# A change to a kernel

A Trainium2 kernel in raw Bass. Each change is traced through the code before it is run; then its result is given, and at the end why.

## The inputs

From the reference program:

~~~python
kernel_name = 'mk_macaron_d2_jaxref_r8_e0b0c8'
~~~

The reference program's inputs, by name, type and shape:

~~~text
L0_attn_x: float32 [4, 512, 128]
L0_attn_wq: float32 [128, 128]
L0_attn_wk: float32 [128, 128]
L0_attn_wv: float32 [128, 128]
L0_attn_out_w: float32 [128, 128]
L0_attn_out_b: float32 [128]
L0_ffn_q_node_w: float32 [15, 128]
L0_ffn_q_node_b: float32 [15]
L0_ffn_q_w1: float32 [16, 128, 64]
L0_ffn_q_b1: float32 [16, 64]
L0_ffn_q_w2: float32 [16, 64, 128]
L0_ffn_q_b2: float32 [16, 128]
L0_ffn_k_node_w: float32 [15, 128]
L0_ffn_k_node_b: float32 [15]
L0_ffn_k_w1: float32 [16, 128, 64]
L0_ffn_k_b1: float32 [16, 64]
L0_ffn_k_w2: float32 [16, 64, 128]
L0_ffn_k_b2: float32 [16, 128]
L0_ffn_v_node_w: float32 [15, 128]
L0_ffn_v_node_b: float32 [15]
L0_ffn_v_w1: float32 [16, 128, 64]
L0_ffn_v_b1: float32 [16, 64]
L0_ffn_v_w2: float32 [16, 64, 128]
L0_ffn_v_b2: float32 [16, 128]
L1_attn_norm_w: float32 [128]
L1_attn_W_in: float32 [128, 512]
L1_attn_conv_w: float32 [256, 4]
L1_attn_conv_b: float32 [256]
L1_attn_W_x: float32 [256, 96]
L1_attn_W_dt: float32 [64, 256]
L1_attn_b_dt: float32 [256]
L1_attn_A_log: float32 [256, 16]
L1_attn_D: float32 [256]
L1_attn_W_out: float32 [256, 128]
L1_ffn_gate_w: float32 [8, 128]
L1_ffn_gate_bias: float32 [8]
L1_ffn_w1: float32 [8, 256, 128]
L1_ffn_w2: float32 [8, 128, 256]
L1_ffn_w3: float32 [8, 256, 128]
L1_ffn_sw1: float32 [256, 128]
L1_ffn_sw2: float32 [128, 256]
L1_ffn_sw3: float32 [256, 128]
~~~

## The kernel

This version passes the check below. Parts that the changes do not touch are left out, as marked.

~~~python
from contextlib import ExitStack
import numpy as np
import concourse.bass as bass
from concourse import mybir
F32 = mybir.dt.float32
F32R = mybir.dt.float32r
BF16 = mybir.dt.bfloat16
ALU = mybir.AluOpType
ACT = mybir.ActivationFunctionType
AX_X = mybir.AxisListType.X
P = 128
T = 512
NT = T // P
BATCHES = 4
PAIRS = BATCHES // 2
LEAVES, LEAF_W, TREES = 16, 64, 3
M1 = LEAVES * LEAF_W // P
STEPS = TREES * M1
EXPERTS, MLPS = 8, 9
MSTEPS = MLPS * 2
MLP_ORDER = [EXPERTS] + list(range(EXPERTS))
HEADS, DH, SLOTS = 16, 8, 6
NSTATE, NHALF = 16, 2
C_RING, C_LOADS = 3, 8
EPS = 1e-5
LEAF_SCALE = float(np.float32(1.0) / np.sqrt(P).astype(np.float32))
HALF_ROOT = float(np.sqrt(np.float32(0.5)))
HEAD_SCALE = float(1.0 / np.sqrt(np.float32(DH)))
LAYERS = ["ffn", "mha", "ffn", "moe", "mamba", "moe"]
UNITS = [(kind, slot) for _ in range(PAIRS) for kind in LAYERS for slot in range(2)]
# ... lines 31 to 51 left out
    for step in range(2 * NS2):
# ... lines 53 to 113 left out
    def __init__(self, sem, kind, per, step=1):
        self.sem, self.kind, self.per, self.step = sem, kind, per, step
        self.made = 0
    def by(self, instruction):
        self.made += 1
        instruction.then_inc(self.sem, self.step)
    def at(self, k, i):
        assert 0 <= k * self.per + i < self.per * COUNT[self.kind]
        return (k * self.per + i + 1) * self.step
    def whole(self):
        assert self.made == self.per * COUNT[self.kind], (self.made, self.per, self.kind)
def program(nc, A, out):
    with ExitStack() as ctx:
        def sb(name, shape, dt=F32, stack=ctx):
            return stack.enter_context(nc.sbuf_tensor(name, shape, dt))
        def sem(name):
            return ctx.enter_context(nc.semaphore(name))
        bank = ctx.enter_context(nc.psum_tensor("bank", [P, 8, T], F32))
# ... lines 132 to 136 left out
        win = [sb(f"win_{s}", [P, 4, P], F32R) for s in "hl"]
# ... lines 138 to 147 left out
        wx = sb("wx", [P, NHALF, 96])
        wdt = sb("wdt", [64, NHALF, P])
        wout = sb("wout", [P, NHALF, P])
# ... lines 151 to 153 left out
        conv_w = col[:, 5:13].rearrange("p (m c) -> p m c", m=NHALF)
        conv_b, b_dt, d_skip = col[:, 13:15], col[:, 15:17], col[:, 17:19]
# ... lines 156 to 158 left out
        ident = sb("ident", [P, P])
# ... lines 160 to 244 left out
        def q_of(h):
            return a_qs[h // 8][:, h % 8 // 2, :]
        def k_of(h):
            return a_ks[h // 8][:, h % 8, :]
# ... lines 249 to 271 stand in the diff
        max_dram = nc.dram_tensor("max_dram", [QUADS, 12, T], BF16, kind="Internal").ap()
        signals = []
        def sig(name, kind, per, step=1):
            signals.append(Signal(sem(name), kind, per, step))
            return signals[-1]
# ... lines 277 to 296 left out
        t_sc = sig("t_sc", "ffn", 1)
        t_bit = sig("t_bit", "ffn", 1)
        t_cnt = sig("t_cnt", "ffn", TREES)
        t_sel = sig("t_sel", "ffn", TREES)
        e_log = sig("e_log", "moe", 1)
        e_sub = sig("e_sub", "moe", 1)
        e_exp = sig("e_exp", "moe", NT)
        e_prt = sig("e_prt", "moe", 1)
# ... lines 305 to 335 left out
        m_hs = sig("m_hs", "moe", MSTEPS)
        m_s2 = sig("m_s2", "moe", MSTEPS)
        m_y = sig("m_y", "moe", 1)
        m_ytr = sig("m_ytr", "moe", 1)
        m_res = sig("m_res", "moe", 1)
# ... lines 341 to 346 left out
        a_fill = sig("a_fill", "pair", 5)
# ... lines 348 to 353 left out
        a_rld = sig("a_rld", "pair", 1, 16)
# ... lines 355 to 365 left out
        a_otr = sig("a_otr", "mha", 4)
        a_norm = sig("a_norm", "mha", 4)
        a_ctr = sig("a_ctr", "mha", 1)
# ... lines 369 to 375 stand in the diff
        n_sil = sig("n_sil", "mamba", 4)
        n_xdb = sig("n_xdb", "mamba", 1)
        n_dtc = sig("n_dtc", "mamba", 1)
# ... lines 379 to 388 left out
        n_poss = sig("n_poss", "mamba", 2)
        n_b0 = sig("n_b0", "mamba", 1, 16)
        n_db0 = sig("n_db0", "mamba", 2)
        n_dts = sig("n_dts", "mamba", 2)
        n_dtxs = sig("n_dtxs", "mamba", 2)
        n_dxt = sig("n_dxt", "mamba", 1)
        n_sxs = sig("n_sxs", "mamba", NSTATE - 1)
        n_das = sig("n_das", "mamba", 2 * NSTATE)
        n_dbs = sig("n_dbs", "mamba", 2 * NSTATE - 2)
        n_scan = sig("n_scan", "mamba", 2 * NSTATE)
        n_hcs = sig("n_hcs", "mamba", 2 * NSTATE)
        n_ya = sig("n_ya", "mamba", 2 * NSTATE)
        n_y = sig("n_y", "mamba", 2)
        n_o = sig("n_o", "mamba", 1)
# ... lines 403 to 409 stand in the diff
            return UNITS[u - 1] == ("mha", 1)
        def ffn_lag(u):
            return FFN_LAG if UNITS[u][1] == 1 else 3 * after_heads(u)
        def norms(u):
            return 2 if UNITS[u][0] == "mamba" else 1
        def scaled_by_act(u):
            return u > 0 and UNITS[u - 1][0] == "mamba"
# ... lines 417 to 424 left out
        def batch_of(u):
            return 2 * (u // PER_PAIR) + UNITS[u][1]
        def smalls(eng):
            eng.wait_ge(small_in, 16 * NSMALL)
# ... lines 429 to 434 stand in the diff
            return (4, 5, 2, 3)[i % 4] if i < RING_OF_4 else 4 + i % 2
        def flat(ap):
            return ap.rearrange("p a b -> p (a b)")
# ... lines 438 to 440 left out
        def _(sp):
            def load(dst, src, signal):
                return sp.dma_start(dst, src).then_inc(signal, 16)
# ... lines 444 to 448 left out
            def head_rows(k, side):
                sp.wait_ge(a_prt.sem, a_prt.at(k, 3 * side + 2))
                if k % 2 == 1:
                    for n in range(2):
                        sp.wait_ge(a_ldq[n].sem, a_ldq[n].at(k - 1, 0))
                        sp.wait_ge(a_ldk[n].sem, a_ldk[n].at(k - 1, 1))
                for slot, n, part in PART_RUNS:
                    for odd in range(2):
# ... lines 457 to 459 left out
                        a_wr.by(sp.dma_start(dst.rearrange("(c d) h t -> (d h) c t", c=n), src))
            def half_queries(k, n):
                sp.wait_ge(a_wr.sem, a_wr.at(k, 5))
                pairs = slice(4 * n, 4 * n + 4)
                a_ldq[n].by(sp.dma_start(a_qs[n][:], stack_dram[0].rearrange("o r h t -> (o r) h t")[:, pairs]))
            def half_keys(k, n):
                sp.wait_ge(a_wr.sem, a_wr.at(k, 11))
                pairs = slice(4 * n, 4 * n + 4)
                for odd in range(2):
                    a_ldk[n].by(sp.dma_start(a_ks[n][64 * odd:64 * odd + 64, odd::2], stack_dram[1, odd][:, pairs]))
            def state_rows(k):
                sp.wait_ge(n_crs.sem, n_crs.at(k, 0))
                n_cwr.by(sp.dma_start(c_dram, n_crow[64:96]))
                sp.wait_ge(n_cwr.sem, n_cwr.at(k, 0))
                n_b0.by(sp.dma_start(n_brow, c_dram[0:1].to_broadcast([P, T])))
                for j in range(C_LOADS):
                    if j == 2:
                        sp.wait_ge(n_db0.sem, n_db0.at(k, 1))
                    if j >= C_RING:
                        sp.wait_ge(n_hcs.sem, n_hcs.at(k, 4 * (j - C_RING) + 3))
                    n_cld[j % C_RING].by(sp.dma_start(n_cs[:, j % C_RING],
                                                      c_dram[NSTATE + 2 * j:NSTATE + 2 * j + 2].unsqueeze(0).to_broadcast([P, 2, T])))
            def combine_rows(k, p):
                sp.wait_ge(e_row.sem, e_row.at(k, 0))
                m_cwr.by(sp.dma_start(comb_dram[p], comb[p]))
                sp.wait_ge(m_cwr.sem, m_cwr.at(k, 0))
                for n in range(EXPERTS // 2):
                    if n == 0 and UNITS[UNITS_OF_EXPERTS[k] - 1][0] == "mamba":
                        sp.wait_ge(n_hcs.sem, n_hcs.at(kth[UNITS_OF_EXPERTS[k] - 1], 2 * NSTATE - 1))
                    if p == 0 and n == 3:
                        sp.wait_ge(unit_done, done_before(UNITS_OF_EXPERTS[k]))
                    m_cld[n].by(sp.dma_start(m_c[p][n],
                                             comb_dram[p, 2 * n:2 * n + 2].unsqueeze(0).to_broadcast([P, 2, T])))
            batch(0)
            for dst, name in ((col, "col"), (ident, "ident"), (tree, "tree")):
# ... lines 495 to 497 left out
            load(stage_b[:], A["bias"], bias_in)
# ... lines 499 to 504 left out
            small = [(t[:], name) for t, name in ((owT, "owT"), (wx, "wx"), (wdt, "wdt"), (wout, "wout"),
# ... lines 506 to 515 left out
            for n, what in enumerate(SPLITS):
                if n >= 2:
                    sp.wait_ge(w_lo.sem, w_lo.at(0, n - 2))
                src = A[what] if isinstance(what, str) else A["mw"][:, what * MW1:(what + 1) * MW1]
                w_in[n % 2].by(sp.dma_start(split_src(n), src))
            for u, (kind, p) in enumerate(UNITS):
                k = kth[u]
                if kind == "mha":
                    if p == 0:
                        sp.wait_ge(unit_done, done_before(u))
                        half_queries(k, 1)
                        half_keys(k, 1)
                    for quad in range(QUADS):
                        if p == 0 and quad == 3:
                            sp.wait_ge(a_s2.sem, a_s2.at(k, NS2 // 2 - 1))
                            half_queries(k + 1, 0)
                            half_keys(k + 1, 0)
                        sp.wait_ge(a_mok.sem, a_mok.at(k, quad))
                        if p == 1:
                            sp.wait_ge(a_mld[quad].sem, a_mld[quad].at(k - 1, 1))
                        a_mwr.by(sp.dma_start(max_dram[quad], a_mT))
                        sp.wait_ge(a_mwr.sem, a_mwr.at(k, quad))
# ... lines 538 to 543 left out
                        if p == 1 and quad == 0:
                            sp.wait_ge(a_s2.sem, a_s2.at(k - 1, NS2 - 1))
                            half_queries(k, 1)
                            half_keys(k, 1)
                if kind == "ffn" and u + 1 < NU and UNITS[u + 1][0] == "mha":
# ... lines 549 to 551 left out
                    if k == 0:
                        sp.wait_ge(rows_in, 64)
                        sp.wait_ge(w_lo.sem, w_lo.at(0, len(SPLITS) - 1))
# ... lines 555 to 561 left out
                if kind == "moe" and u % PER_PAIR >= PER_PAIR - 2:
                    if p == 1:
                        for n in range(2):
                            sp.wait_ge(m_res.sem, m_res.at(k - 1 + n, 0))
                            b = batch_of(u - 1 + n)
                            load(out[b].rearrange("t p d -> p t d"), X[:, b], x_out)
            sp.wait_ge(x_out, 16 * BATCHES)
        @block.gpsimd
        def _(pool):
# ... lines 571 to 594 left out
            def hand_over(u, i):
                if u + 1 < NU:
                    prologue(u + 1, stage_at(POOL_STAGES, i, UNITS[u + 1][0], UNITS[u][0]))
            def blank(pair, n):
                for odd in range(2):
                    other = a_ks[n][64 * (1 - odd):64 * (1 - odd) + 64, odd::2]
                    a_fill.by(nc.gpsimd.memset(other.bitcast(F32), 0.0))
                    pool.wait_ge(a_fill.sem, a_fill.at(pair, 2 * n + odd))
# ... lines 603 to 610 left out
            for u, (kind, p) in enumerate(UNITS):
                k = kth[u]
                if kind == "ffn":
                    prologue(u + 1, "guess")
                    if u + 1 < NU and UNITS[u + 1][0] == "mha":
# ... lines 616 to 618 left out
                        blank(kth[u + 1] // 2, 0)
                if kind == "moe":
                    for i in range(MSTEPS):
                        hand_over(u, i - MOE_LAG * p)
                if kind == "mha":
# ... lines 624 to 629 left out
                        if p == 1:
                            pool.wait_ge(a_pv.sem, a_pv.at(k - 1, (11, 15)[n]))
                        a_vok.by(nc.gpsimd.tensor_copy(
                            a_v[:, :, heads, 0:DH], a_vs[:].rearrange("p t (h d) -> p t h d", d=DH)[:, :, heads]))
# ... lines 634 to 642 stand in the diff
                        if i % 4 == 0:
                            pool.wait_ge(n_cld[j % C_RING].sem, n_cld[j % C_RING].at(k, j // C_RING))
                        if i >= 4:
                            pool.wait_ge(n_ya.sem, n_ya.at(k, i - 4))
                        n_hcs.by(nc.gpsimd.tensor_tensor(n_hc[:, i % 4, :], n_h[:, i % 4, :],
                                                         n_cs[:, j % C_RING, i // 2 % 2, :], ALU.mult))
                        if i % 2 == 1:
                            hand_over(u, i // 2)
                unit_end(pool, u)
        @block.scalar
        def _(act):
            def bias_part(first, src):
                b_hi.by(act.activation(parts_b[first:P], src[first:P], ACT.Copy))
            def tree_split(t, which):
                act.wait_ge(fw_in[2 * t + which], 16)
                fw_hi.by(act.activation(fw_part(t, which, 0), stage_fw[:, t, which, :], ACT.Copy))
# ... lines 659 to 664 left out
            r_hi.by(act.activation(rw[0][:], stage_rw, ACT.Copy))
# ... lines 666 to 670 left out
            def prologue(u, stage):
                if u == NU:
                    return
                kind, p = UNITS[u]
                k = kth[u]
                if stage == "norm":
                    act.wait_ge(g_off.sem, g_off.at(kth[u - 1], 0))
                    for t in range(NT):
                        ins = act.activation(xm[p][:, t, :] if kind == "mamba" else xn[:, p, t, :], X[:, batch_of(u), t, :],
                                             ACT.Identity, bias=shift[:, t:t + 1],
                                             scale=rstd[:, norms(u) - 1, t:t + 1])
                    g_xn.by(ins)
                if stage == "high":
                    act.wait_ge(g_tr.sem, g_tr.at(u, 0))
                    g_xh.by(act.activation(xT[0][:, p, :], bank[:, 7, :], ACT.Copy,
                                           scale=norm_w if kind == "mamba" else 1.0))
# ... lines 687 to 699 left out
            def ffn(u, k):
# ... lines 701 to 743 left out
            def probs(k, qt):
# ... lines 745 to 747 left out
                f_prob.by(act.activation(f_p[:, qt % 2, :], bank[:, 5, :], ACT.Exp, bias=f_s[:, 1, qt:qt + 1],
                                         scale=LEAF_SCALE, accum_out=f_s[:, 2, qt:qt + 1]))
# ... lines 750 to 753 left out
            def moe(u, k):
                p = UNITS[u][1]
                for i in range(MSTEPS + 1):
                    if i < MSTEPS:
# ... lines 758 to 760 left out
                        elif i >= 2:
                            act.wait_ge(m_hs.sem, m_hs.at(k, i - 2))
                        m_silu.by(act.activation(m_sl[:, i % 2, :], bank[:, i % 2, :], ACT.Silu))
                    hand_over(u, i - MOE_LAG * p)
                act.wait_ge(m_s2.sem, m_s2.at(k, MSTEPS - 1))
                m_y.by(act.activation(m_yT[:], bank[:, 6, :], ACT.Copy))
            def mha(u, k):
# ... lines 768 to 772 left out
                for s_ in range(NS2):
# ... lines 774 to 784 left out
                    if s_ >= HEAD_LAG[p] + 5 and s_ >= 1:
                        hand_over(u, s_ - HEAD_LAG[p])
                if p == 1:
                    heads_out(k - 1, 2 * QUADS - 1)
            def head_job(k, job, n):
                b = job_bank(HEADS_JOBS.index((job, k % 2, n)))
                if job == "turn":
# ... lines 792 to 794 left out
                    a_mok.by(act.activation(a_mT, bank[0:12, b, 0:T // 2].bitcast(BF16), ACT.Copy))
                if job == "vals":
# ... lines 797 to 799 left out
                    a_vst.by(act.activation(flat(a_vs[:]), bank[:, b, :], ACT.Copy))
                if job == "ctr":
                    act.wait_ge(a_ctr.sem, a_ctr.at(k, 0))
                    a_cok.by(act.activation(a_o[:], bank[:, b, :], ACT.Copy))
            def heads_out(k, quad):
                act.wait_ge(a_pv.sem, a_pv.at(k, NT * quad + NT - 1))
                if quad == QUADS:
                    act.wait_ge(a_out.sem, a_out.at(k, 0))
                elif quad >= 1:
# ... lines 809 to 827 stand in the diff
                for m in range(2):
                    act.wait_ge(n_dtp.sem, n_dtp.at(k, m))
                    n_abss.by(act.activation(n_abs[:, m, :], bank[:, m, :], ACT.Abs, bias=b_dt[:, m:m + 1]))
                act.wait_ge(n_abss.sem, n_abss.at(k, 1))
                n_us.by(act.activation(n_u, n_abs, ACT.Exp, scale=-1.0))
                act.wait_ge(n_us.sem, n_us.at(k, 0))
                for m in range(2):
                    n_lns.by(act.activation(n_ln[:, m], n_u[:, m], ACT.Ln, bias=1.0))
                    n_sqs.by(act.activation(n_sq[:, m], n_u[:, m], ACT.Square, scale=HALF_ROOT))
                for i in range(2):
                    act.wait_ge(n_dts.sem, n_dts.at(k, i))
                    decays(k, i)
# ... lines 840 to 846 stand in the diff
            def decays(k, i):
                if i >= 4:
# ... lines 849 to 859 stand in the diff
                    prologue(u + 1, stage_at(ACT_STAGES, i, UNITS[u + 1][0], UNITS[u][0]))
            for stage in ACT_STAGES.values():
                prologue(0, stage)
# ... lines 863 to 865 left out
            for u, (kind, p) in enumerate(UNITS):
                {"ffn": ffn, "moe": moe, "mha": mha, "mamba": mamba}[kind](u, kth[u])
                unit_end(act, u)
        @block.vector
        def _(dve):
            V = nc.vector
            def bias_rest(first, src, n):
                dve.wait_ge(b_hi.sem, b_hi.at(0, n))
                b_lo.by(V.tensor_tensor(rest_b[first:P], src[first:P], parts_b[first:P], ALU.subtract))
            def tree_split(t, which):
                dve.wait_ge(fw_hi.sem, fw_hi.at(0, 2 * t + which))
                fw_lo.by(V.tensor_tensor(fw_part(t, which, 1), stage_fw[:, t, which, :],
                                         fw_part(t, which, 0).bitcast(F32), ALU.subtract))
            def first_splits(stage):
                if stage == "stats":
                    dve.wait_ge(early_in, 16 * NEARLY)
                    dve.wait_ge(r_hi.sem, r_hi.at(0, 0))
                    V.tensor_tensor(rw[1][:], stage_rw, rw[0][:].bitcast(F32), ALU.subtract)
                if stage == "rows":
# ... lines 885 to 891 left out
            def step(ins):
                steps[0] += 1
                ins.then_inc(dve_step, 1)
                dve.wait_ge(dve_step, steps[0])
            def newton(u):
                w = norms(u)
                y, v, z, to = (a[:, 0:w] for a in (y0, ve, y2, rstd))
# ... lines 899 to 912 left out
            def prologue(u, stage):
# ... lines 914 to 925 left out
                if stage == "rows":
# ... lines 927 to 929 left out
                    scale = rstd[:, norms(u) - 1]
# ... lines 931 to 934 left out
                        ins = V.tensor_scalar(xm[p][:, t, :] if kind == "mamba" else xn[:, p, t, :],
                                              X[:, batch_of(u), t, :], mv[:, t, 0:1], scale[:, t:t + 1],
                                              ALU.subtract, ALU.mult)
# ... lines 938 to 940 left out
                    g_xl.by(V.scalar_tensor_tensor(xT[1][:, p, :], bank[:, 7, :], norm_w if kind == "mamba" else 1.0,
                                                   xT[0][:, p, :].bitcast(F32), ALU.mult, ALU.subtract))
# ... lines 943 to 998 left out
            def add_rows(b, src, scale=1.0):
                return V.scalar_tensor_tensor(flat(X[:, b]), src, scale, flat(X[:, b]), ALU.mult, ALU.add)
            def ffn(u, k, p):
# ... lines 1002 to 1057 left out
            def moe(u, k, p):
# ... lines 1059 to 1109 left out
            def rotate(k, p, side, c):
# ... lines 1111 to 1115 left out
                a_took.by(V.scalar_tensor_tensor((full, other)[c], bank[:, 7, :], HEAD_SCALE if side == 0 else 1.0,
                                                 rope[:, c, :], ALU.mult, ALU.mult))
                if c == 1:
                    dve.wait_ge(a_took.sem, a_took.at(k, 2 * side + 1))
                    a_rotd.by(V.tensor_tensor(full, full, other, ALU.add))
            def residual(k, p, side, c):
                dve.wait_ge(a_prt.sem, a_prt.at(k, 3 * side + c))
                a_res.by(V.tensor_tensor(a_rot(p)[0], a_rot(p)[0], a_parts[:, c, :], ALU.subtract))
            def head_job(k, job, n, batch):
                if job == "rows":
                    normalise(k, n)
                if job == "out":
                    dve.wait_ge(a_out.sem, a_out.at(k, 0))
                    a_fin.by(add_rows(batch, bank[:, job_bank(HEADS_JOBS.index((job, k % 2, n))), :]))
# ... lines 1130 to 1138 left out
            def max_parts(k, quad):
                dve.wait_ge(a_m1.sem, a_m1.at(k, quad * NS1 + NS1 - 1))
                step(V.tensor_copy(a_mp[:, quad, :, 0, :], a_mx[:, quad]))
                step(V.tensor_tensor(a_mr[:], a_mx[:, quad], a_mp[:, quad, :, 0, :], ALU.subtract))
# ... lines 1143 to 1187 stand in the diff
                    n_db0.by(V.tensor_tensor(drive(m), n_dtx[:, m], n_brow, ALU.mult))
                for i in range(2 * NSTATE):
                    if i < 2:
                        dve.wait_ge(n_db0.sem, n_db0.at(k, i))
                    else:
                        dve.wait_ge(n_dbs.sem, n_dbs.at(k, i - 2))
                    dve.wait_ge(n_das.sem, n_das.at(k, i))
                    if i >= 4:
# ... lines 1196 to 1213 stand in the diff
            for stage in DVE_STAGES.values():
                prologue(0, stage)
                first_splits(stage)
            for u, (kind, p) in enumerate(UNITS):
                {"ffn": ffn, "moe": moe, "mha": mha, "mamba": mamba}[kind](u, kth[u], p)
                unit_end(dve, u)
        @block.tensor
        def _(pe):
            mm = nc.tensor.matmul
            pe.wait_ge(early_in, 16 * NEARLY)
            def product(dst, w, x, start=True, stop=True):
                mm(dst, w[0], x[0], start=start, stop=False)
                mm(dst, w[0], x[1], start=False, stop=False)
                return mm(dst, w[1], x[0], start=False, stop=stop)
            def xs(p):
                return [xT[0][:, p, :], xT[1][:, p, :]]
            def rows(dst, src, idn):
                for t in range(NT):
                    ins = nc.tensor.transpose(dst(t), src(t), idn)
                return ins
            def back(b, src):
                return rows(lambda t: bank[:, b, t * P:(t + 1) * P], lambda t: src[:, t * P:(t + 1) * P], ident[:])
            def prologue(u, stage):
                if u == NU:
                    return
                kind, p = UNITS[u]
                k = kth[u]
                if stage == "turn":
                    pe.wait_ge(g_xn.sem, g_xn.at(u, 0))
                    src = xm[p] if kind == "mamba" else xn[:, p]
                    g_tr.by(rows(lambda t: bank[:, 7, t * P:(t + 1) * P], lambda t: src[:, t, :], ident[:]))
                if kind == "ffn":
# ... lines 1246 to 1274 left out
            def ready(u):
                kind, p = UNITS[u]
                pe.wait_ge(g_xl.sem, g_xl.at(u, 0))
            def ffn(u, k, p):
# ... lines 1279 to 1350 left out
            def moe(u, k, p):
# ... lines 1352 to 1355 left out
                for i in range(MSTEPS + 2):
                    if i < MSTEPS:
# ... lines 1358 to 1360 left out
                        elif i >= 2:
                            pe.wait_ge(m_hs.sem, m_hs.at(k, i - 2))
                        m_a.by(product(bank[:, i % 2, :], [mw[c][:, e, m, :] for c in range(2)], x))
                        m_b.by(product(bank[:, 2 + i % 2, :], [mw[c][:, e, 2 + m, :] for c in range(2)], x))
                    if i >= 2:
                        i2 = i - 2
                        e, m = MLP_ORDER[i2 // 2], i2 % 2
                        pe.wait_ge(m_hs.sem, m_hs.at(k, i2))
# ... lines 1369 to 1379 left out
            def rows_of_y(k):
                pe.wait_ge(m_y.sem, m_y.at(k, 0))
                m_ytr.by(back(7, m_yT))
            def mha(u, k, p):
# ... lines 1384 to 1388 left out
                for s_ in range(NS2 + 3 * p):
                    at = NS2 * p + s_
                    if s_ < NS2:
                        g, kt, pair = s_ // (2 * NT), s_ // 2 % NT, s_ % 2
# ... lines 1393 to 1436 left out
            def head_job(k, job, n):
# ... lines 1438 to 1440 left out
                if job == "vals":
                    pe.wait_ge(g_xl.sem, g_xl.at(UNITS_OF_HEADS[k], 0))
                    p = k % 2
                    for t in range(NT):
                        ins = product(bank[:, b, t * P:(t + 1) * P], [xT[c][:, p, t * P:(t + 1) * P] for c in range(2)],
                                      [aw[c][:, 4, :] for c in range(2)])
                    a_vpr.by(ins)
                if job == "slot":
# ... lines 1449 to 1452 left out
                    for c in range(nh):
                        h = 4 * quad + h0 + c
                        mm(bank[:, b, c * w:(c + 1) * w], q_of(h)[:, qt * P:(qt + 1) * P], k_of(h)[:, 0:w],
                           start=True, stop=False)
                        ins = mm(bank[:, b, c * w + qt * P:(c + 1) * w], identb, mask_qk, start=False, stop=True)
                    a_s1.by(ins)
                if job == "turn":
                    pe.wait_ge(a_mpt.sem, a_mpt.at(k, n))
                    tr = bank[0:12, b, 0:T // 2].bitcast(BF16)
                    a_mtr.by(rows(lambda t: tr[:, t * P:(t + 1) * P], lambda t: flat(a_mp[:, n, t]), identb))
                if job == "rows":
                    pe.wait_ge(a_osb.sem, a_osb.at(k, n))
                    a_otr.by(back(b, a_o))
                if job == "ctr":
                    pe.wait_ge(a_norm.sem, a_norm.at(k, QUADS - 1))
                    a_ctr.by(rows(lambda t: bank[:, b, t * P:(t + 1) * P], lambda t: a_rows[:, t, :], ident[:]))
                if job == "out":
                    pe.wait_ge(a_cok.sem, a_cok.at(k, 0))
# ... lines 1471 to 1502 stand in the diff
                    pe.wait_ge(n_dtxs.sem, n_dtxs.at(k, m))
                    ins = rows(lambda t: dtx_rows(t)[:, m * P:(m + 1) * P],
                               lambda t: n_dtx[:, m, t * P:(t + 1) * P], ident[:])
# ... lines 1506 to 1532 stand in the diff
            for stage in PE_STAGES.values():
                prologue(0, stage)
            for u, (kind, p) in enumerate(UNITS):
                {"ffn": ffn, "moe": moe, "mha": mha, "mamba": mamba}[kind](u, kth[u], p)
# ... lines 1537 to 1595 left out
def layouts(a):
# ... lines 1597 to 1604 left out
    fw1, fw2, bias = zeros(P, TREES, M1 * P), zeros(P, TREES, M1, P), const["bias"]
# ... lines 1606 to 1634 left out
    for at, name in ((13, "conv_b"), (15, "b_dt"), (17, "D")):
        col[:, at:at + 2] = a[f"L1_attn_{name}"].reshape(NHALF, P).T
    d["gate_b"] = np.broadcast_to(a["L1_ffn_gate_bias"], (P, EXPERTS))
    d.update(fw1=fw1.reshape(P, -1), fw2=fw2.reshape(P, -1), bias=bias, rw=rw, col=col, mw=mw.reshape(P, -1), mw2=mw2)
# ... lines 1639 to 1655 left out
~~~

## The check

Each version is built for the chip and then run in the instruction-level simulator with its race detector on. The run must end, and the outputs must be finite and agree with the reference within bounds. A version can fail by a data race, a semaphore race, a deadlock, NaN or inf, wrong values, a read of memory that it has not written, or a refusal by the build. The simulator fills memory that was never written with NaN and refuses most reads of bytes that still belong to an earlier tile.

## Change 1, to the kernel above

~~~diff
--- before.py
+++ after.py
@@ -249,23 +249,24 @@
         def a_rot(p):
             return [xn[:, b].rearrange("p t d -> p (t d)") for b in (p, 1 - p)]
         s = ExitStack()
+        n_dt = sb("n_dt", [P, NHALF, T], F32, s)
+        n_part = [sb("n_part0", [P, 4, T], F32, s)]
+        n_hc = sb("n_hc", [P, 4, T], F32, s)
+        n_h = sb("n_h", [P, 4, T], F32, s)
+        n_da = sb("n_da", [P, 4, T], F32, s)
         n_xp = sb("n_xp", [P, NHALF, T + 4], F32, s)
-        n_xc = sb("n_xc", [P, NHALF, T], F32, s)
-        n_sz = sb("n_sz", [P, NHALF, T], F32, s)
-        n_dt = sb("n_dt", [P, NHALF, T], F32, s)
-        n_da = sb("n_da", [P, 4, T], F32, s)
-        n_h = sb("n_h", [P, 4, T], F32, s)
-        n_hc = sb("n_hc", [P, 4, T], F32, s)
-        n_sx = sb("n_sx", [P, 2, NT, NHALF * P], F32, s)
+        n_part.append(sb("n_part1", [P, 4, T], F32, s))
         n_cs = sb("n_cs", [P, C_RING, 2, T], F32, s)
         n_bT = sb("n_bT", [P, NT, NSTATE], F32, s)
         s.close()
-        n_dtx = n_xp[:, :, 0:T]
+        n_xc, n_sz = ([n_part[p][:, c:c + 2] for p in range(2)] for c in (0, 2))
+        n_pos, n_cor = ([n_part[1 - p][:, c:c + 2] for p in range(2)] for c in (0, 2))
+        n_sx = [n_part[1 - p][:].rearrange("p (s q) t -> p s (q t)", s=2).rearrange("p s (c d) -> p s c d", c=NT)
+                for p in range(2)]
+        n_dtx = n_xp[:, :, 4:4 + T]
         n_brow = n_cs[:, 2, 0, :]
-        n_cv, n_dtr, n_crow = n_hc[:, 0:2, :], n_hc[0:64, 2, :], n_hc[:, 3, :]
-        n_abs, n_u, n_ln, n_sq, n_db = n_h[:, 0:2], n_h[:, 2:4], n_da[:, 0:2], n_da[:, 2:4], n_da[:, 0:2]
-        n_pos, n_cor = (n_sx[:, c].rearrange("p c d -> p (c d)").rearrange("p (m t) -> p m t", m=NHALF)
-                        for c in range(2))
+        n_dtr, n_crow, n_db = n_hc[0:64, 0, :], n_hc[:, 1, :], n_hc[:, 2:4, :]
+        n_abs, n_u, n_ln, n_sq = n_h[:, 0:2], n_h[:, 2:4], n_da[:, 0:2], n_da[:, 2:4]
         stack_dram = nc.dram_tensor("stack_dram", [2, 2, P // 2, HEADS // 2, T], BF16, kind="Internal").ap()
         comb_dram = nc.dram_tensor("comb_dram", [2, EXPERTS, T], F32, kind="Internal").ap()
         c_dram = nc.dram_tensor("c_dram", [2 * NSTATE, T], F32, kind="Internal").ap()
@@ -369,7 +370,7 @@
         a_cok = sig("a_cok", "mha", 1)
         a_out = sig("a_out", "mha", 1)
         n_in = sig("n_in", "mamba", 4)
-        n_fill = sig("n_fill", "mamba", 1)
+        n_fill = sig("n_fill", "pair", 1)
         n_xps = sig("n_xps", "mamba", 2)
         n_cvs = sig("n_cvs", "mamba", 1)
         n_cvp = sig("n_cvp", "mamba", 1)
@@ -403,7 +404,7 @@
         kth = [sum(1 for v in UNITS[:u] if v[0] == UNITS[u][0]) for u in range(len(UNITS))]
         NU = len(UNITS)
         def runs_on(u):
-            return UNITS[u] in (("ffn", 0), ("moe", 0), ("mha", 0), ("mha", 1)) or after_experts(u + 1)
+            return UNITS[u] in (("ffn", 0), ("moe", 0), ("mha", 0), ("mha", 1), ("mamba", 0)) or after_experts(u + 1)
         def after_experts(u):
             return 0 < u < NU and UNITS[u - 1] == ("moe", 1)
         def after_heads(u):
@@ -429,6 +430,8 @@
             eng.wait_ge(init_done, 1)
         def drive(i):
             return bank[:, (0, 1, 6)[i % 3], :]
+        def gate_bank(p, m):
+            return bank[:, (2 + m, (7, 6)[m])[p], :]
         def dtx_rows(c):
             return bank[:, 4 + c // 2, c % 2 * NHALF * P:(c % 2 + 1) * NHALF * P]
         def job_bank(i):
@@ -634,9 +637,10 @@
                     if p == 1:
                         prologue(u + 1, "guess")
                 if kind == "mamba":
-                    if after_experts(u):
-                        pool.wait_ge(m_hs.sem, m_hs.at(kth[u - 1], MSTEPS - 1))
-                    n_fill.by(nc.gpsimd.memset(n_xp[:, :, 0:3], 0.0))
+                    if p == 0:
+                        n_fill.by(nc.gpsimd.memset(n_xp[:, :, 0:3], 0.0))
+                    else:
+                        pool.wait_ge(n_o.sem, n_o.at(k - 1, 0))
                     for i in range(2 * NSTATE):
                         pool.wait_ge(n_scan.sem, n_scan.at(k, i))
                         j = i // 4
@@ -809,19 +813,22 @@
                     act.wait_ge(a_otr.sem, a_otr.at(k, quad - 1))
                 a_osb.by(act.activation(a_o[:], bank[:, 6, :], ACT.Copy))
             def mamba(u, k):
+                p = UNITS[u][1]
+                def gate(m):
+                    act.wait_ge(n_in.sem, n_in.at(k, 2 + m))
+                    n_sil.by(act.activation(n_sz[p][:, m, :], gate_bank(p, m), ACT.Silu))
                 for m in range(2):
                     act.wait_ge(n_in.sem, n_in.at(k, m))
-                    n_xps.by(act.activation(n_xp[:, m, 3:3 + T], bank[:, m, :], ACT.Copy))
-                for m in range(2):
-                    act.wait_ge(n_in.sem, n_in.at(k, 2 + m))
-                    n_sil.by(act.activation(n_sz[:, m, :], bank[:, 2 + m, :], ACT.Silu))
-                for m in range(2):
-                    if m == 0:
-                        act.wait_ge(n_cvs.sem, n_cvs.at(k, 0))
-                        n_sil.by(act.activation(n_xc[:, m, :], n_cv[:, m, :], ACT.Silu))
-                    else:
-                        act.wait_ge(n_cvp.sem, n_cvp.at(k, 0))
-                        n_sil.by(act.activation(n_xc[:, m, :], bank[:, 5, :], ACT.Silu, bias=conv_b[:, 1:2]))
+                    n_xps.by(act.activation(n_xp[:, m, 3:3 + T], bank[:, 4 + m, :], ACT.Copy))
+                gate(0)
+                if p == 0:
+                    gate(1)
+                act.wait_ge(n_cvs.sem, n_cvs.at(k, 0))
+                n_sil.by(act.activation(n_xc[p][:, 0], n_xc[p][:, 0], ACT.Silu))
+                act.wait_ge(n_cvp.sem, n_cvp.at(k, 0))
+                n_sil.by(act.activation(n_xc[p][:, 1], bank[:, 5, :], ACT.Silu, bias=conv_b[:, 1:2]))
+                if p == 1:
+                    gate(1)
                 act.activation(preload, half[:, 0, 0:NT], ACT.Exp)
                 act.wait_ge(n_xdb.sem, n_xdb.at(k, 0))
                 n_dtc.by(act.activation(n_dtr, bank[0:64, 4, :], ACT.Copy))
@@ -840,7 +847,7 @@
                 act.wait_ge(n_dxt.sem, n_dxt.at(k, 0))
                 for n in range(NSTATE):
                     if n + 1 < NSTATE:
-                        inputs(k, n + 1)
+                        inputs(k, p, n + 1)
                         decays(k, 2 * n + 2)
                         decays(k, 2 * n + 3)
                     hand_over(u, n - 1)
@@ -849,11 +856,11 @@
                     act.wait_ge(n_scan.sem, n_scan.at(k, i - 4))
                 n_das.by(act.activation(n_da[:, i % 4, :], n_dt[:, i % 2, :], ACT.Exp,
                                         scale=amat[:, i % 2, i // 2:i // 2 + 1]))
-            def inputs(k, n):
+            def inputs(k, p, n):
                 if n >= 3:
                     act.wait_ge(n_dbs.sem, n_dbs.at(k, 2 * n - 5))
                 for c in range(NT):
-                    ins = act.activation(n_sx[:, n % 2, c, :], dtx_rows(c), ACT.Copy, scale=n_bT[:, c, n:n + 1])
+                    ins = act.activation(n_sx[p][:, n % 2, c, :], dtx_rows(c), ACT.Copy, scale=n_bT[:, c, n:n + 1])
                 n_sxs.by(ins)
             def hand_over(u, i):
                 if u + 1 < NU:
@@ -1143,45 +1150,62 @@
                 step(V.tensor_copy(a_mp[:, quad, :, 1, :], a_mr[:]))
                 step(V.tensor_tensor(a_mx[:, quad], a_mr[:], a_mp[:, quad, :, 1, :], ALU.subtract))
                 a_mpt.by(V.tensor_copy(a_mp[:, quad, :, 2, :], a_mx[:, quad]))
-            def mamba(u, k, p):
-                b = batch_of(u)
+            def own_rows(p, b):
                 for t in range(NT):
                     ins = V.tensor_scalar(xn[:, p, t, :], X[:, b, t, :], mv[:, t, 0:1], rstd[:, 0, t:t + 1],
                                           ALU.subtract, ALU.mult)
                 step(ins)
                 V.tensor_tensor(X[:, b], X[:, b], xn[:, p], ALU.add)
-                dve.wait_ge(n_fill.sem, n_fill.at(k, 0))
+            def convolve(k, p):
+                to = n_xc[p][:, 0]
+                dve.wait_ge(n_fill.sem, n_fill.at(k // 2, 0))
                 dve.wait_ge(n_xps.sem, n_xps.at(k, 0))
-                step(V.tensor_scalar(n_cv[:, 0, :], n_xp[:, 0, 0:T], conv_w[:, 0, 0:1], conv_b[:, 0:1],
-                                        ALU.mult, ALU.add))
+                step(V.tensor_scalar(to, n_xp[:, 0, 0:T], conv_w[:, 0, 0:1], conv_b[:, 0:1], ALU.mult, ALU.add))
                 for c in range(1, 4):
-                    ins = V.scalar_tensor_tensor(n_cv[:, 0, :], n_xp[:, 0, c:c + T], conv_w[:, 0, c:c + 1],
-                                                 n_cv[:, 0, :], ALU.mult, ALU.add)
+                    ins = V.scalar_tensor_tensor(to, n_xp[:, 0, c:c + T], conv_w[:, 0, c:c + 1], to, ALU.mult, ALU.add)
                     if c < 3:
                         step(ins)
                 n_cvs.by(ins)
+            def gated(k, p, m):
+                dve.wait_ge(n_ya.sem, n_ya.at(k, 2 * NSTATE - 2 + m))
+                step(V.scalar_tensor_tensor(n_db[:, m, :], n_xc[p][:, m, :], d_skip[:, m:m + 1], bank[:, 2 + m, :],
+                                            ALU.mult, ALU.add))
+                n_y.by(V.tensor_tensor(n_db[:, m], n_db[:, m], n_sz[p][:, m], ALU.mult))
+            def add_states(k, p, b):
+                dve.wait_ge(n_o.sem, n_o.at(k, 0))
+                return add_rows(b, bank[:, (7, 6)[p], :])
+            def mamba(u, k, p):
+                b = batch_of(u)
+                if p == 0:
+                    own_rows(p, b)
+                convolve(k, p)
                 if after_experts(u):
                     mixed(kth[u - 1], batch_of(u - 1))
+                if p == 1:
+                    own_rows(p, b)
+                    gated(k - 1, 0, 0)
                 dve.wait_ge(n_xdb.sem, n_xdb.at(k, 0))
                 n_crs.by(V.tensor_copy(n_crow[64:96], bank[64:96, 4, :]))
+                if p == 1:
+                    gated(k - 1, 0, 1)
                 for m in range(2):
                     dve.wait_ge(n_abss.sem, n_abss.at(k, m))
-                    n_poss.by(V.tensor_scalar(n_pos[:, m], bank[:, m, :], b_dt[:, m:m + 1], 0.0, ALU.add, ALU.max))
+                    n_poss.by(V.tensor_scalar(n_pos[p][:, m], bank[:, m, :], b_dt[:, m:m + 1], 0.0, ALU.add, ALU.max))
                 dve.wait_ge(n_btp.sem, n_btp.at(k, 0))
                 n_bts.by(V.tensor_copy(flat(n_bT[:]), bank[:, 5, 0:NT * NSTATE]))
                 dve.wait_ge(n_us.sem, n_us.at(k, 0))
                 dve.wait_ge(n_poss.sem, n_poss.at(k, 1))
-                step(V.tensor_scalar(n_cor, n_u, 1.0, -1.0, ALU.add, ALU.add))
-                step(V.tensor_tensor(n_pos, n_pos, n_u, ALU.add))
+                step(V.tensor_scalar(n_cor[p], n_u, 1.0, -1.0, ALU.add, ALU.add))
+                step(V.tensor_tensor(n_pos[p], n_pos[p], n_u, ALU.add))
                 dve.wait_ge(n_sil.sem, n_sil.at(k, 3))
                 for m in range(2):
                     dve.wait_ge(n_lns.sem, n_lns.at(k, m))
-                    step(V.tensor_tensor(n_cor[:, m], n_ln[:, m], n_cor[:, m], ALU.subtract))
+                    step(V.tensor_tensor(n_cor[p][:, m], n_ln[:, m], n_cor[p][:, m], ALU.subtract))
                     dve.wait_ge(n_sqs.sem, n_sqs.at(k, m))
-                    step(V.scalar_tensor_tensor(n_cor[:, m], n_sq[:, m], -1.0, n_cor[:, m], ALU.mult, ALU.max))
-                    n_dts.by(V.scalar_tensor_tensor(n_dt[:, m], n_cor[:, m], 0.0, n_pos[:, m], ALU.min, ALU.add))
+                    step(V.scalar_tensor_tensor(n_cor[p][:, m], n_sq[:, m], -1.0, n_cor[p][:, m], ALU.mult, ALU.max))
+                    n_dts.by(V.scalar_tensor_tensor(n_dt[:, m], n_cor[p][:, m], 0.0, n_pos[p][:, m], ALU.min, ALU.add))
                     dve.wait_ge(n_dts.sem, n_dts.at(k, m))
-                    n_dtxs.by(V.tensor_tensor(n_dtx[:, m], n_dt[:, m], n_xc[:, m], ALU.mult))
+                    n_dtxs.by(V.tensor_tensor(n_dtx[:, m], n_dt[:, m], n_xc[p][:, m], ALU.mult))
                 dve.wait_ge(n_b0.sem, n_b0.at(k, 0))
                 for m in range(2):
                     dve.wait_ge(n_dtxs.sem, n_dtxs.at(k, m))
@@ -1196,18 +1220,17 @@
                         dve.wait_ge(n_hcs.sem, n_hcs.at(k, i - 4))
                     n_scan.by(V.tensor_tensor_scan(n_h[:, i % 4, :], n_da[:, i % 4, :], drive(i), 0.0,
                                                    ALU.mult, ALU.add))
+                    if i == 1 and p == 1:
+                        step(add_states(k - 1, 0, b - 1))
                     if i % 2 == 1:
                         hand_over(u, i // 2)
+                if p == 0:
+                    return
                 for at in range(NSTATE, NSTATE + 2):
                     hand_over(u, at)
-                dve.wait_ge(n_scan.sem, n_scan.at(k, 2 * NSTATE - 1))
                 for m in range(2):
-                    dve.wait_ge(n_ya.sem, n_ya.at(k, 2 * NSTATE - 2 + m))
-                    step(V.scalar_tensor_tensor(n_db[:, m, :], n_xc[:, m, :], d_skip[:, m:m + 1], bank[:, 2 + m, :],
-                                                   ALU.mult, ALU.add))
-                    n_y.by(V.tensor_tensor(n_db[:, m], n_db[:, m], n_sz[:, m], ALU.mult))
-                dve.wait_ge(n_o.sem, n_o.at(k, 0))
-                add_rows(b, bank[:, 6, :])
+                    gated(k, p, m)
+                add_states(k, p, b)
             def hand_over(u, i):
                 if u + 1 < NU:
                     prologue(u + 1, stage_at(DVE_STAGES, i, UNITS[u + 1][0], UNITS[u][0]))
@@ -1471,32 +1494,71 @@
                     for t in range(NT):
                         ins = mm(bank[:, b, t * P:(t + 1) * P], a_o[:, t * P:(t + 1) * P], owT[:], start=True, stop=True)
                     a_out.by(ins)
-            def mamba(u, k, p):
-                x = xs(p)
-                ready(u)
-                for n in range(4):
-                    n_in.by(product(bank[:, n, :], [win[c][:, n, :] for c in range(2)], x))
-                    if n == 1 and after_experts(u):
-                        rows_of_y(kth[u - 1])
+            def project(k, p, n):
+                to = bank[:, 4 + n, :] if n < 2 else gate_bank(p, n - 2)
+                n_in.by(product(to, [win[c][:, n, :] for c in range(2)], xs(p)))
+            def convolve(k):
                 pe.wait_ge(n_xps.sem, n_xps.at(k, 1))
-                pe.wait_ge(n_fill.sem, n_fill.at(k, 0))
+                pe.wait_ge(n_fill.sem, n_fill.at(k // 2, 0))
                 for c in range(4):
                     ins = mm(bank[:, 5, :], taps[:, c, :], n_xp[:, 1, c:c + T], start=c == 0, stop=c == 3)
                 n_cvp.by(ins)
+            def back_to_scan(k, p, i):
+                n, m = divmod(i, NHALF)
+                pe.wait_ge(n_sxs.sem, n_sxs.at(k, n - 1))
+                if i >= 3:
+                    pe.wait_ge(n_scan.sem, n_scan.at(k, i - 3))
+                n_dbs.by(rows(lambda t: drive(i)[:, t * P:(t + 1) * P],
+                              lambda t: n_sx[p][:, n % 2, t, m * P:(m + 1) * P], ident[:]))
+            def gather(k, i):
+                pe.wait_ge(n_hcs.sem, n_hcs.at(k, i))
+                n_ya.by(mm(bank[:, 2 + i % 2, :], ident[:], n_hc[:, i % 4, :], start=i < 2, stop=i >= 2 * NSTATE - 2))
+            def out_of_states(k, p):
+                pe.wait_ge(n_y.sem, n_y.at(k, 1))
+                if p == 0:
+                    pe.wait_ge(n_sil.sem, n_sil.at(k + 1, 0))
+                for t in range(NT):
+                    for m in range(2):
+                        ins = mm(bank[:, (7, 6)[p], t * P:(t + 1) * P], n_db[:, m, t * P:(t + 1) * P], wout[:, m, :],
+                                 start=m == 0, stop=m == 1)
+                n_o.by(ins)
+            def mamba(u, k, p):
+                last = 2 * NSTATE - 1
+                if p == 0:
+                    ready(u)
+                    project(k, p, 0)
+                    project(k, p, 1)
+                    if after_experts(u):
+                        rows_of_y(kth[u - 1])
+                    project(k, p, 2)
+                    project(k, p, 3)
+                    convolve(k)
+                else:
+                    project(k, p, 2)
+                    convolve(k)
+                    gather(k - 1, last - 3)
+                    gather(k - 1, last - 2)
+                    pe.wait_ge(n_scan.sem, n_scan.at(k - 1, last - 2))
+                    project(k, p, 3)
                 if after_experts(u):
                     pe.wait_ge(m_res.sem, m_res.at(kth[u - 1], 0))
                 for m in range(2):
-                    pe.wait_ge(n_sil.sem, n_sil.at(k, 2 + m))
-                    ins = mm(bank[0:96, 4, :], wx[:, m, :], n_xc[:, m, :], start=m == 0, stop=m == 1)
+                    pe.wait_ge(n_sil.sem, n_sil.at(k, 2 - p + m))
+                    ins = mm(bank[0:96, 4, :], wx[:, m, :], n_xc[p][:, m, :], start=m == 0, stop=m == 1)
                 n_xdb.by(ins)
+                if p == 1:
+                    gather(k - 1, last - 1)
+                    gather(k - 1, last)
                 pe.wait_ge(n_dtc.sem, n_dtc.at(k, 0))
                 for m in range(2):
                     n_dtp.by(mm(bank[:, m, :], wdt[:, m, :], n_dtr, start=True, stop=True))
                 for c in range(NT):
                     for m in range(2):
-                        ins = mm(bank[:, 5, c * NSTATE:(c + 1) * NSTATE], n_xc[:, m, c * P:(c + 1) * P],
+                        ins = mm(bank[:, 5, c * NSTATE:(c + 1) * NSTATE], n_xc[p][:, m, c * P:(c + 1) * P],
                                  wx[:, m, 64:64 + NSTATE], start=m == 0, stop=m == 1)
                 n_btp.by(ins)
+                if p == 1:
+                    out_of_states(k - 1, 0)
                 pe.wait_ge(n_bts.sem, n_bts.at(k, 0))
                 pe.wait_ge(n_crs.sem, n_crs.at(k, 0))
                 for m in range(NHALF):
@@ -1506,27 +1568,25 @@
                 n_dxt.by(ins)
                 pe.wait_ge(n_poss.sem, n_poss.at(k, 1))
                 pe.wait_ge(n_abss.sem, n_abss.at(k, 1))
-                for i in range(2 * NSTATE + 4):
-                    n, m = divmod(i, NHALF)
-                    if 1 <= n < NSTATE:
-                        pe.wait_ge(n_sxs.sem, n_sxs.at(k, n - 1))
-                        if i >= 3:
-                            pe.wait_ge(n_scan.sem, n_scan.at(k, i - 3))
-                        n_dbs.by(rows(lambda t: drive(i)[:, t * P:(t + 1) * P],
-                                      lambda t: n_sx[:, n % 2, t, m * P:(m + 1) * P], ident[:]))
+                for i in range(2, last + 1):
+                    back_to_scan(k, p, i)
+                    if p == 0 and i >= last - 1:
+                        if i == last - 1:
+                            ready(u + 1)
+                        project(k + 1, 1, i + 1 - last)
                     if i >= 4:
-                        pe.wait_ge(n_hcs.sem, n_hcs.at(k, i - 4))
-                        n_ya.by(mm(bank[:, 2 + m, :], ident[:], n_hc[:, i % 4, :], start=n == 2, stop=n == NSTATE + 1))
-                    if m == 1:
-                        hand_over(u, n - 1)
+                        gather(k, i - 4)
+                    if i % 2 == 1:
+                        hand_over(u, i // 2 - 1)
+                if p == 0:
+                    return
+                for i in range(last + 1, last + 5):
+                    gather(k, i - 4)
+                    if i % 2 == 1:
+                        hand_over(u, i // 2 - 1)
                 hand_over(u, NSTATE + 1)
                 hand_over(u, NSTATE + 2)
-                pe.wait_ge(n_y.sem, n_y.at(k, 1))
-                for t in range(NT):
-                    for m in range(2):
-                        ins = mm(bank[:, 6, t * P:(t + 1) * P], n_db[:, m, t * P:(t + 1) * P], wout[:, m, :],
-                                 start=m == 0, stop=m == 1)
-                n_o.by(ins)
+                out_of_states(k, p)
             def hand_over(u, i):
                 if u + 1 < NU:
                     prologue(u + 1, stage_at(PE_STAGES, i, UNITS[u + 1][0], UNITS[u][0]))
~~~

### Trace

1. Hunks in order.
- Layout: `n_dt`, `n_part0`, `n_hc`, `n_h`, `n_da`, `n_xp`, `n_part1`, `n_cs`. `n_xc`/`n_sz` sit in `n_part[p]`; `n_pos`/`n_cor`/`n_sx` in `n_part[1-p]`; `n_dtx` starts at column 4; `n_dtr`, `n_crow`, `n_db` occupy `n_hc` slots 0, 1, 2-3.
- `n_fill`: one per pair.
- `runs_on`: gains `("mamba", 0)`.
- `gate_bank`: banks 2, 3 for p=0 and 7, 6 for p=1.
- Pool: memset only at p=0, the `m_hs` wait goes; at p=1 a wait on `n_o(k-1)`.
- ACT: projections read from banks 4, 5; SiLU order depends on p; `inputs` takes p.
- DVE: `own_rows`, `convolve`, `gated`, `add_states`; the tail of mamba 0 moves into mamba 1.
- PE: projections 0, 1 of mamba 1 move into the loop of mamba 0; the last four gathers and the output product of mamba 0 move into mamba 1.
- SP: no hunk; `state_rows` is unchanged.

2. Space. Bytes before `n_cs`, old: 4128 + 3·4096 + 4·8192 = 49184. New: 4096 + 4·8192 + 4128 + 8192 = 49184. Total and `n_cs` offset are equal. What the expert buffers overlay here, which bears on the removed `m_hs` wait, stands in omitted lines. `n_dtx` spans columns 4..515 of 516: in bounds, and clear of the zero columns 0..2. At p=1 `n_xps` rewrites 3..514, so the one fill still serves.

3. Does mamba 1 write `n_part1` while `n_sx[0]` is read there? The last state n=15 uses half 1, slots 2-3; n=14 uses half 0. `project(k+1, 1, 0)` is issued at i=30, after n=14's transposes (i=28, 29). DVE `convolve` writes slot 0 after `n_xps`, after that product. The gate writes slot 2 after `n_in(k, 2)`, issued after i=31. The Trainium skill's TensorE page says matmuls start and complete in program order, so this closes.

4. Does mamba 1's scratch in `n_part0` overwrite live data of mamba 0? `gated(k - 1, 0, 0)` and `gated(k - 1, 0, 1)` precede the `n_poss` writes on DVE's queue, and the first op of each is a `step`. The ACT writes of `n_sx[1]` follow `n_dxt`, later still. Closed by the order in `mamba`.

5. PSUM. Banks 4, 5 hold `dtx_rows`; the last ACT read signals `n_sxs(14)`, and `back_to_scan(30)` waits for it before `project(k+1, 1, 0)`. Bank 6 is `drive(29)` since 29 % 3 = 2; `project(k, p, 3)` follows a wait for `n_scan(k-1, 29)`. Bank 7 is freed by `ready(u + 1)`, then read by `gate(0)`; `out_of_states(k-1, 0)` waits for `n_sil(k, 0)`. Banks 0, 1: `n_dtp` follows `gather(31)`, which waits for `n_hcs(31)`, which follows scan 31. Banks 2, 3: the new accumulation starts after `n_y(k-1, 1)`. All closed.

6. `n_hc` slots at the seam. Slots 0 and 1 were last gathered at i=28 and 29, both before `n_xdb(k)`, for which `n_dtc` and `n_crs` wait. `n_db` slot 2 is written after `n_ya(30)`, slot 3 after `n_ya(31)`. Pool's slots 2, 3 in mamba 1 wait on `n_o(k-1)`. Closed. `n_h` is reused after `n_dtp`, thus after `n_hcs(31)`.

7. Deadlock? DVE at p=1 runs `convolve`, then waits for `n_ya(30)`. PE reaches `gather(30)` after the wx product, which needs `n_sil(k, 1)` and `(k, 2)`; those need `n_cvs` and `n_cvp`, both issued earlier. `ready(u+1)` at i=30 needs DVE's `g_xl` from a hand-over of index at most 14; the stage tables are left out. No printed cycle. Counts hold: 4 `n_in`, 4 `n_sil`, 32 `n_ya`, 30 `n_dbs`, 1 `n_o` per unit.

8. The remaining seam buffer is `n_cs`, written by SP's DMA and read by Pool. With `C_RING` 3, load j fills slot j % 3. Pool uses j = i // 4, so i = 28..31 read load 7, in slot 1; i=31 reads `n_cs[:, 1, 1, :]`. In the next unit `state_rows(k)` issues j=0 into slot 0, j=1 into slot 1. Its printed waits before j=1 are `n_crs(k, 0)` and `n_cwr(k, 0)`; `n_hcs` is waited on only for `j >= C_RING`, and `n_db0` only at j=2. Is Pool's i=31 multiply of mamba 0 ordered before load j=1 of mamba 1?

9. Follow `n_crs(k, 0)` backwards. On DVE it comes after `gated(k - 1, 0, 0)`, which waits for `n_ya(k-1, 30)`, and after the wait on `n_xdb(k)`. `gather(30)` waits for `n_hcs(k-1, 30)`, count 31 within the unit, not 32. `n_xdb` is issued before `gather(30)`, after only gathers 28, 29. `gather(31)` is issued later, and the DVE wait on it, `gated(k - 1, 0, 1)`, stands after `n_crs`. Scan waits reach only `n_hcs(27)`. SP's own last `n_hcs` wait for k-1 was at 4·4+3 = 19. So i=28, 29, 30 are covered, i=31 is not.

10. Could a barrier cover it? `runs_on` now includes `("mamba", 0)`, the change that lets mamba 1 begin without mamba 0's ending. The call site of `state_rows` lies in omitted lines; the diff changes nothing there. Pool's new `n_o` wait orders Pool after PE, not SP after Pool. Pool's i=31 hand-over follows the multiply, but no printed signal of it reaches `n_crs`. The DMA page says engines do not wait on semaphores themselves; any semaphore wait happens on the issuing sequencer before dispatch, and its waits lack this edge. In time the multiply will usually be finished, since `n_cwr` adds a DMA round trip, but nothing makes it so.

11. Other seam accesses. `n_brow` in slot 2 was last read under load 5, i=20..23: covered. `c_dram` is rewritten after load 7 was consumed by i=28: covered. `add_states(k-1, 0, b-1)` at i=1 is a `step` before `hand_over(u, 0)`, so the next unit's statistics on that batch follow it.

12. Weighing: values, banks and counts agree on the printed lines. The fault met first is the unordered pair on `n_cs[:, 1, 1]`: SP's load j=1 of mamba 1 against Pool's `n_hcs(31)` of mamba 0. A detector that follows semaphore order should report it as a data race. The omitted call site and overlays leave some doubt. Forecast: a data race.

Verdict before the run: it fails with a data race (chance of passing: 27 in 100).

### Result

The version failed with a data race.

~~~text
RaceCondition: Single-core race (core 0)
WRITE(n_cs) without proper synchronization with prior op READ(n_cs) which is Pool instruction #70, but this WRITE is only synchronized with Pool instructions through #69. The current op is SDMA packets on HWDGE queue of SP (qSPDynamicHW) engines 0,1,2,3,4,5,6,7,8,9,10,11,12,13,14,15 (#125 on engine 0).
Prior Instruction I-621 :  PL TensorTensor wait:S[n_ya]>=28 out=[dt.float32@n_hc_set+1536:[[2048, 128], [1, 512]]] in=[dt.float32@n_h_set+1536:[[2048, 128], [1, 512]], dt.float32@n_cs_set+1536:[[3072, 128], [1, 512]]] op=AluOpType.mult  update:S[n_hcs]++1
Current Instruction I-246 :  SP DMACopy out=[dt.float32@n_cs_set+1024:[[3072, 128], [1, 1024]]] in=[dt.float32@c_dram_set+9216:[[0, 128], [1, 1024]]] queue=qSPDynamicHW mode=Copy oob_is_err=True cce_op=AluOpType.bypass single_packet=False ant_dge_precooked=True  update:S[n_cld_1]+=16
~~~

## Trying a fix

Steps 8 to 10 found it. I-621 waits for `n_ya` 28, hence i=31 of unit 0; offset 1536 is `n_cs[:, 1, 1]`. I-246 reads `c_dram` from 9216 = 18·512, load j=1. Pool #69 is i=30. SP must wait for `n_hcs` 31 before that load.

~~~diff
--- before.py
+++ after.py
@@ -477,4 +477,6 @@
                 n_b0.by(sp.dma_start(n_brow, c_dram[0:1].to_broadcast([P, T])))
                 for j in range(C_LOADS):
+                    if j == 1 and k % 2 == 1:
+                        sp.wait_ge(n_hcs.sem, n_hcs.at(k - 1, 2 * NSTATE - 1))
                     if j == 2:
                         sp.wait_ge(n_db0.sem, n_db0.at(k, 1))
~~~

The issuing queue now waits for Pool's last multiply of mamba 0 before slot 1 is rewritten. That multiply needs only scan 31, load 7 and `n_ya` 27 of the same unit, so no cycle arises. Later `n_hcs` increments follow the counted ones on Pool. No count or space changes. Slots 0 and 2 were already covered. The remaining risk is a later fault, most likely where the new layout meets the expert buffers in left-out lines. Chance of passing: 77 in 100.

The patched version failed with a data race.

~~~text
RaceCondition: Single-core race (core 0)
READ(n_part1) without proper synchronization with prior op WRITE(m_c0) that updates m_cld_0 to 48, but this READ only waited on m_cld_0 >= 32. The prior op is SDMA packets on HWDGE queue of SP (qSPDynamicHW) engines 0,1,2,3,4,5,6,7,8,9,10,11,12,13,14,15 (#133 on engine 0).
Prior Instruction I-264 :  SP DMACopy wait:S[n_hcs]>=64 out=[dt.float32@m_c0_set:[[3072, 128], [1, 1024]]] in=[dt.float32@comb_dram_set:[[0, 128], [1, 1024]]] queue=qSPDynamicHW mode=Copy oob_is_err=True cce_op=AluOpType.bypass single_packet=False ant_dge_precooked=True  update:S[m_cld_0]+=16
Current Instruction I-5241 : DVE TensorTensor wait:S[dve_step]>=178 out=[dt.float32@n_hc_set+1536:[[2048, 128], [1, 512]]] in=[dt.float32@n_hc_set+1536:[[2048, 128], [1, 512]], dt.float32@n_part1_set+1536:[[2048, 128], [1, 512]]] op=AluOpType.mult  update:S[n_y]++1
~~~

### A second try, on top of the first

The first race is gone; a second one that it hid shows. I-264 is load n=0 of `combine_rows`, started after `n_hcs` 64, the last multiply of mamba 1. I-5241 is the last line of `gated(k, 1, 1)`: it reads offset 1536 of `n_part1`, which is `n_sz[1][:, 1]`. `m_c0` overlays those bytes. By the layout arithmetic `n_part1` fills bytes 40992 to 49184, where `n_sx` stood before; its reads ended before `n_hcs` 31. The moved layout put the gate there, read after `n_ya` 31. The load must follow that read. `n_y` 1 of the unit signals it, and implies `n_hcs` 31 through `gather`. A 4096-byte load touching slot 3 starts above 43040, so it can reach only `n_part1` and `n_cs`.

~~~diff
--- before.py
+++ after.py
@@ -491,5 +491,5 @@
                 for n in range(EXPERTS // 2):
                     if n == 0 and UNITS[UNITS_OF_EXPERTS[k] - 1][0] == "mamba":
-                        sp.wait_ge(n_hcs.sem, n_hcs.at(kth[UNITS_OF_EXPERTS[k] - 1], 2 * NSTATE - 1))
+                        sp.wait_ge(n_y.sem, n_y.at(kth[UNITS_OF_EXPERTS[k] - 1], 1))
                     if p == 0 and n == 3:
                         sp.wait_ge(unit_done, done_before(UNITS_OF_EXPERTS[k]))
~~~

`n_y` 1 follows every read of `n_part1` in mamba 1 on the in-order vector queue, and the gathers before it carry `n_hcs` 31, so `n_cs` stays covered for loads 1 and 2 as well. Load 3 keeps `unit_done`. The state loads are already issued, so `n_y` needs nothing behind this wait, unless a left-out hand-over stage waits for `m_cld`, which is unlikely. Later overlays in the second pair remain the main risk. Chance of passing: 76 in 100.

The patched version passed the check.

Both races are gone and the version passes in the simulator; it was not run on a chip. The patch cures the faults with two waits that supply missing edges. The second gives up an overlap: the expert loads of the next unit no longer start before the gate of mamba 1 has been read. Loads 1 and 2 wait too, though the run does not show that each needs it. That `state_rows` is issued earlier rests on left-out lines.

## Why change 1 failed

The deciding rule, from the messages and the code: a DMA write needs a semaphore path from the last read of the bytes that it replaces when that read is made by another engine than the one that issues the DMA.

Before the change DVE finished `n_ya` 31 and `n_o` inside each unit, ahead of the next `n_crs`, and that protected slot 1 of `n_cs`. The change defers `gated(k - 1, 0, 1)` until after `n_crs(k, 0)`.

The second fault breaks the same rule. A wait for the last multiply frees only buffers whose reads have all ended by then. The old layout kept such a buffer, `n_sx`, under the first expert load. The new layout puts the gate there, and `gated` reads it after the last gather, so the load has to wait for `n_y`.

On a chip nothing else holds the DMA of the first race back, as the Trainium skill's DMA page has only the issuing sequencer's waits order it, so harm is possible, though it needs a late Pool.

The trace in hindsight. Steps 8 and 9 decided the first race, and their findings hold. Step 10's doubt about the left-out call site of `state_rows` is settled: no wait there covered multiply 31. Step 2 compared the totals and left the expert overlay open, and the second race lay there. The total and the offset of `n_cs` were equal, but what stood just before `n_cs` had changed from `n_sx` to `n_part1`, with a later last read. Step 11's list of other seam accesses asked about DMA writes only at the seam between the two mamba units; the seam from mamba 1 to the experts needed the same question. Step 7 rested on left-out stage tables; the patched version runs to the end with the same stage code, so no deadlock arises there.

To carry over. When the tail of one unit is moved into the start of the next, or its buffers are laid out anew, recheck every place that a DMA queue refills at a unit's start: find which final read of those bytes the trigger of the load still follows. Equal totals say nothing about that.
